# A change to a kernel

A Trainium2 kernel in raw Bass. Each change is traced through the code before it is run; then its result is given, and at the end why.

## The inputs

From the reference program:

~~~python
kernel_name = 'mk_flamingo_gated_d1_seqx_r8_41ea64'
~~~

The reference program's inputs, by name, type and shape:

~~~text
x: float32 [64, 64, 256]
ctx_2048: float32 [64, 64, 256]
mask_1xSxS2_ff0: float32 [1, 64, 64]
g_xattn: float32 [1]
g_ffn: float32 [1]
L0_xattn_Wq: float32 [256, 2048]
L0_xattn_bq: float32 [2048]
L0_xattn_Wk: float32 [256, 512]
L0_xattn_bk: float32 [512]
L0_xattn_Wv: float32 [256, 512]
L0_xattn_bv: float32 [512]
L0_xattn_Wo: float32 [2048, 256]
L0_xattn_qn_w: float32 [128]
L0_xattn_kn_w: float32 [128]
L0_ffn_gate_w: float32 [8, 256]
L0_ffn_expert_fc1: float32 [8, 176, 256]
L0_ffn_expert_fc2: float32 [8, 176, 256]
L0_ffn_expert_proj: float32 [8, 256, 176]
L0_ffn_shared_fc1: float32 [704, 256]
L0_ffn_shared_fc2: float32 [704, 256]
L0_ffn_shared_proj: float32 [256, 704]
L0_ffn_shared_gate_w: float32 [1, 256]
~~~

## The kernel

This version passes the check below. Parts that the changes do not touch are left out, as marked.

~~~python
from contextlib import ExitStack
import numpy as np
import concourse.bass as bass
from concourse import mybir
F32 = mybir.dt.float32
F32R = mybir.dt.float32r
F16 = mybir.dt.float16
BF16 = mybir.dt.bfloat16
U32 = mybir.dt.uint32
I32 = mybir.dt.int32
ACT = mybir.ActivationFunctionType
ALU = mybir.AluOpType
AX = mybir.AxisListType
P = 128
C = 256
KC = C // P
HD = 128
NH = 16
NKV = 4
GQ = NH // NKV
SEQ = 64
BANK = 512
Q8 = 8
QF = NH * HD
KVF = NKV * HD
# ... lines 26 to 28 left out
NE = 8
F_SHARED = 704
F_MOE = 176
SH_CHUNKS = -(-F_SHARED // P)
SH_TAIL = F_SHARED - (SH_CHUNKS - 1) * P
RAW_CHUNKS = 4
HALF_ROWS = P // 2
GROUP = 512
GT = GROUP // P
# ... lines 38 to 42 left out
    eng.matmul(out, stat_hi, mov_lo, start=False, stop=False)
    return eng.matmul(out, stat_lo, mov_hi, start=False, stop=last)
# ... lines 45 to 50 stand in the diff
    return bank.rearrange("p (m f) -> p m f", m=2 * KC), dst[:, c, :, :]
def attention_pass(nc, ins, kept, scratch):
    x_tok = ins["x"].rearrange("b s c -> (b s) c")
    ctx_tok = ins["ctx"].rearrange("b s c -> (b s) c")
    T = x_tok.shape[0] // P
    x1_dram, x2h_dram, x2l_dram = scratch["x1"], scratch["x2h"], scratch["x2l"]
    x2_dram, sorted_x = scratch["x2"], scratch["sorted_x"]
    ident, logits = kept["ident"], kept["logits"]
    ZP = 96
    ZC = sorted_x.shape[0] * C // (T * ZP)
    with ExitStack() as es:
        def sb(name, shape, dt=F32):
            return es.enter_context(nc.sbuf_tensor(name, shape, dt))
        def sem(name):
# ... lines 65 to 71 stand in the diff
        gate_rows = sb("gate_rows", [NE + 1, C])
        gate_t = sb("gate_t", [P, KC, NE + 1])
# ... lines 74 to 87 left out
        qk = sb("qk", [P, QF + KVF])
        sq_junk = sb("sq_junk", [P, QF + KVF], BF16)
# ... lines 90 to 92 left out
        v32 = sb("v32", [P, KVF])
        v_own = sb("v_own", [P, 2, 2, KVF], F32R)
# ... lines 95 to 108 left out
        zeros = sb("zeros", [ZP, ZC])
# ... lines 110 to 129 left out
        proj_done = sem("proj_done")
# ... lines 131 to 149 left out
        raw_fc_in, cleared, x1_out, x2_out = kept["raw_fc_in"], kept["cleared"], kept["x1_out"], kept["x2_out"]
        prep_turned, prep_high, prep_low = kept["prep_turned"], kept["prep_high"], kept["prep_low"]
# ... lines 152 to 158 stand in the diff
        bank_of = (4, 0, 1, 2, 3, 4)
        FIRST_ORDER = (0, 1, 2, 5, 3, 4)
        def weight_piece(w, col, h, l):
            rows = w.rearrange("(k p) n -> p k n", p=P)
            return (h[:, :, col:col + BANK], l[:, :, col:col + BANK], rows[:, :, col % QF:col % QF + BANK])
# ... lines 164 to 166 left out
        wo_rows = ins["Wo"].rearrange("(h p) n -> p h n", p=P)
        pieces = [own_columns(ins["Wk"], 0, wkv_h, wkv_l), weight_piece(ins["Wq"], 0, wq_h, wq_l),
                  weight_piece(ins["Wq"], BANK, wq_h, wq_l), own_columns(ins["Wv"], KVF, wkv_h, wkv_l),
                  weight_piece(ins["Wq"], 2 * BANK, wq_h, wq_l), weight_piece(ins["Wq"], 3 * BANK, wq_h, wq_l)]
# ... lines 171 to 204 left out
        def _(sp):
# ... lines 206 to 219 left out
            load_bias(0, ins["bk"], QF)
            load_piece(1)
            load_bias(1, ins["bq"][0:2 * BANK], 0)
# ... lines 223 to 225 left out
            load_bias(2, ins["bv"], QF + KVF)
            load_tile(0, 1, 1)
            load_bias(3, ins["bq"][2 * BANK:QF], 2 * BANK)
            sp.dma_start(mask[0:SEQ, :], ins["mask"][0, :, :]).then_inc(consts_in, 16)
            sp.dma_start(mask[SEQ:P, :], ins["mask"][0, :, :]).then_inc(consts_in, 16)
            for n, w in enumerate((ins["qn"], ins["kn"])):
                sp.dma_start(norm_rows[:, n, :], w.partition_broadcast(P)).then_inc(consts_in, 16)
                sp.dma_start(norm_cols[:, n:n + 1], w.rearrange("(p a) -> p a", a=1)).then_inc(consts_in, 16)
            sp.dma_start(gate_rows[0:NE, :], ins["gate_w"]).then_inc(consts_in, 16)
            sp.dma_start(gate_rows[NE:NE + 1, :], ins["shared_gate_w"]).then_inc(consts_in, 16)
            for n, g in enumerate((ins["g_xattn"], ins["g_ffn"])):
                sp.dma_start(kept["gates"][:, n:n + 1], g.partition_broadcast(P)).then_inc(consts_in, 16)
            def step(k, p, t):
# ... lines 239 to 241 left out
                    load_tile(*at(k, p, 2), t + 2)
                if isinstance(t, int) and t == 0:
                    for n in range(WO_FIRST, len(pieces)):
                        load_piece(n)
                if isinstance(t, int) and t == T:
                    for c in range(RAW_CHUNKS, SH_CHUNKS):
                        sp.wait_ge(prep_turned, c - RAW_CHUNKS + 1)
                        r = min(P, F_SHARED - c * P)
# ... lines 250 to 255 stand in the diff
                        for f, w in enumerate((ins["shared_fc1"], ins["shared_fc2"])):
                            sp.dma_start(kept["raw_fc"][:, c, f, :], w[c * P:(c + 1) * P, :]).then_inc(raw_fc_in, 16)
                if has(t, 0):
                    sp.dma_start(sorted_x[bass.ds(t * (ZP * ZC // C), ZP * ZC // C), :].rearrange(
                        "(p a) c -> p (a c)", p=ZP), zeros[:, :]).then_inc(cleared, 16)
                    wait_for(sp, x1_ready, t - 1)
                    sp.dma_start(xr[:, p, :], x_tok[bass.ds(t * P, P), :]).then_inc(xr_in[p], 16)
                if has(t, -2):
# ... lines 264 to 268 left out
                    sp.dma_start(x2h_dram[:, :, cols].rearrange("k p n -> p k n"),
                                 x2_h[:, p, :, :].bitcast(F32)).then_inc(x2_out[p], 16)
                    sp.dma_start(x2l_dram[:, :, cols].rearrange("k p n -> p k n"),
                                 x2_l[:, p, :, :].bitcast(F32)).then_inc(x2_out[p], 16)
# ... lines 273 to 344 left out
        def _(act):
# ... lines 346 to 348 left out
            def x_highs(t):
                act.wait_ge(x_turned, t + 1)
                wait_for(act, proj_done, t * 6)
# ... lines 352 to 380 left out
            def step(k, p, t):
# ... lines 382 to 387 left out
                if drain:
                    act.wait_ge(proj_done, 6 * T)
# ... lines 390 to 405 left out
                if has(t, -2):
# ... lines 407 to 411 left out
                    wait_for(act, x2_out[p], pk * 32)
# ... lines 413 to 472 left out
                if first:
                    act.activation(tanh_g[:, :], kept["gates"][:, :], ACT.Tanh).then_inc(gates_done, 1)
            turns(step)(act)
        @block.vector
        def _(dve):
# ... lines 478 to 508 left out
            def add_bias(t, j):
                dve.wait_ge(proj_done, t * 6 + nth(t, j))
# ... lines 511 to 517 left out
                dst = v32[:, :] if j == 5 else qk[:, col:col + BANK]
# ... lines 519 to 539 left out
            dve.memset(zeros[:, :], 0.0).then_inc(zeros_ready, 1)
# ... lines 541 to 582 left out
            def shared_low(n):
                dve.wait_ge(prep_high, n + 1)
                view, high = up_view(work[:, up_bank[n], :], w12_h, n)
                dve.tensor_tensor(up_view(work[:, up_bank[n], :], w12_l, n)[1], view, high, ALU.subtract
                                  ).then_inc(prep_low, 1)
# ... lines 588 to 685 left out
        def _(pe):
            def turn_tile(p, t):
                pe.wait_ge(xn_ready, t + 1)
                for s, src in enumerate((xn[:, :], ct[:, p, :])):
                    for kc in range(KC):
                        at_ = (s * KC + kc) * P
                        ins_ = pe.transpose(turn[:, 1, at_:at_ + P], src[:, kc * P:kc * P + P], ident[:, :])
                ins_.then_inc(x_turned, 1)
            def project(t, j):
# ... lines 695 to 705 left out
                src = 1 if j in (0, 5) else 0
# ... lines 707 to 712 left out
                ins_.then_inc(proj_done, 1)
            def turn_heads(j):
                col = QF if j == 0 else (j - 1) * BANK
                bank = j % 2
# ... lines 717 to 720 left out
            def scores(t, u):
                for pair in range(GQ):
                    h = u * Q8 + 2 * pair
                    g = h // GQ
                    for b in range(2):
                        own = slice(b * SEQ, b * SEQ + SEQ)
                        at_ = (2 * pair + b) * SEQ
# ... lines 728 to 763 left out
            def turn_up(c):
                r = min(P, F_SHARED - c * P)
                for m in range(2 * KC):
                    f, kc = m // KC, m % KC
                    at_ = m * P if r == P else kc * P + f * HALF_ROWS
                    ins_ = pe.transpose(work[:, up_bank[c], at_:at_ + r],
                                        kept["raw_fc"][0:r, c % RAW_CHUNKS, f, kc * P:(kc + 1) * P], ident[0:r, 0:r])
# ... lines 771 to 782 left out
            def step(k, p, t):
# ... lines 784 to 786 left out
                if drain:
                    pe.wait_ge(raw_fc_in, RAW_CHUNKS * 32)
                    pe.wait_ge(proj_taken, 6 * T)
                    for n in range(3):
                        turn_up(n)
# ... lines 792 to 798 stand in the diff
                        turn_probs(t - 1, 0)
                    if has(t, 0):
                        project(t, j)
                    if j == 2 and has(t, -2):
                        pe.wait_ge(xn2_ready, t - 1)
                        for kc in range(KC):
                            ins_ = pe.transpose(yb[:, C + kc * P:C + kc * P + P], xn2[:, p, kc * P:kc * P + P], ident[:, :])
# ... lines 806 to 810 left out
                for u in range(2):
# ... lines 812 to 815 left out
                    if u == 1 and has(t, -2):
                        pe.wait_ge(x2_split, t - 1)
                        for kc in range(KC):
                            ins_ = pe.matmul(yb[:, 0:NE + 1], x2t[:, kc, :], gate_t[:, kc, :],
                                             start=(kc == 0), stop=(kc == KC - 1))
                        ins_.then_inc(lg_done, 1)
                    if has(t, -1):
# ... lines 823 to 825 left out
                        elif u == 0:
                            pe.wait_ge(s_taken, t * 2)
                            pe.wait_ge(prep_low, 2)
# ... lines 829 to 852 left out
def ffn_pass(nc, ins, kept, scratch, out):
    T = kept["logits"].shape[1]
    NG = T // GT
    x1_dram, x2h_dram, x2l_dram = scratch["x1"], scratch["x2h"], scratch["x2l"]
    x2_dram, sorted_x, sorted_y, part_dram = scratch["x2"], scratch["sorted_x"], scratch["sorted_y"], scratch["part"]
    out_tok = out.rearrange("b s c -> (b s) c")
    ident, logits, tanh_g = kept["ident"], kept["logits"], kept["tanh_g"]
    NB = sorted_x.shape[0] // P
    FA, FB = P, F_MOE - P
    F2 = 2 * F_MOE
    HALF = P // 2
    FULL = SH_CHUNKS - 1
    assert SH_TAIL == HALF and FB <= HALF
    BEFORE = NG - 4
# ... lines 867 to 870 left out
    with ExitStack() as es:
        def sb(name, shape, dt=F32):
            return es.enter_context(nc.sbuf_tensor(name, shape, dt))
        def sem(name):
            return es.enter_context(nc.semaphore(name))
        w12_h, w12_l = shared_up(kept["early_w"])
        W12 = SH_CHUNKS * 2 * KC * P
        wp_h = kept["early_w"][:, 2 * W12:2 * W12 + SH_CHUNKS * C].rearrange("p (c n) -> p c n", c=SH_CHUNKS)
# ... lines 879 to 883 left out
        ep_h = ex_all[:, 2 * EX_FC:2 * EX_FC + EX_P].rearrange("p (s n) -> p s n", s=2)
        ep_l = ex_all[:, 2 * EX_FC + EX_P:].rearrange("p (s n) -> p s n", s=2)
# ... lines 886 to 894 stand in the diff
        hit, left = (work2[:, i * T * NE:(i + 1) * T * NE].rearrange("p (t e) -> p t e", e=NE) for i in range(2))
        before = [sb(f"before{i}", [P, T // 2 + T, NE]) for i in range(2)]
# ... lines 897 to 902 left out
        slot = sb("slot", [P, 2, T], U32)
        n_blocks, start_row = sb("n_blocks", [P, NE]), sb("start_row", [P, NE])
# ... lines 905 to 913 stand in the diff
        act_s = sb("act_s", [P, 2, GROUP])
        hid = sb("hid", [P, 2, GROUP])
        hid_h, hid_l = sb("hid_h", [P, 2, GROUP], F32R), sb("hid_l", [P, 2, GROUP], F32R)
        XR = 4
        xrow = sb("xrow", [P, XR, C])
        xb = raw_p[:, 0:4 * C].rearrange("p (m b c) -> p m b c", m=2, b=2)
        yb_sb = raw_p[:, 4 * C:8 * C].rearrange("p (m b c) -> p m b c", m=2, b=2)
        silu_b = raw_p[:, 8 * C:8 * C + 2 * F_MOE].rearrange("p (b c) -> p b c", b=2)
# ... lines 922 to 925 left out
        ht_l = hid_l[:, :, 0:2 * P].rearrange("p m (b f) -> p m b f", b=2)
        ps = es.enter_context(nc.psum_tensor("ps", [P, 8, BANK], F32))
# ... lines 928 to 934 stand in the diff
        route = sem("route")
        route_exp, gate_exp = sem("route_exp"), sem("gate_exp")
# ... lines 937 to 939 left out
        xrow_out = kept["xrow_out"]
        xg_in = [sem(f"xg_in{i}") for i in range(2)]
# ... lines 942 to 955 left out
        y_in = kept["y_in"]
        prep = [("fc", c) for c in range(SH_CHUNKS)]
        prep += [("proj", (c, c + 1)) for c in range(0, SH_CHUNKS, 2)]
        ex_prep = [(e, kind) for e in range(NE) for kind in range(KC + 1)]
        beside = {(2 + m // 2 // SH_CHUNKS, m // 2 % SH_CHUNKS): (m, m + 1) for m in range(0, len(ex_prep), 2)}
        gather_order = [n for pair in zip(range(BEFORE, NG), range(BEFORE)) for n in pair]
        own_tiles, older_tiles = {4: (0, 1), 5: (2, 3)}, {1: (0, 1), 2: (2, 3)}
        order = gather_order[:-2] + [BEFORE - 1, NG - 1]
        jobs = [(n, x1_dram, part_dram, n % 2) for n in range(BEFORE)]
        jobs += [(n, x1_dram if n >= BEFORE else part_dram, out_tok, i % 4) for i, n in enumerate(order)]
        job_of = {n: BEFORE + i for i, n in enumerate(order)}
# ... lines 967 to 970 left out
        def rows_of_hidden(c):
# ... lines 972 to 978 stand in the diff
                if m < FULL:
                    views.append((bank[:, i * C:(i + 1) * C], dst[:, m, :]))
                else:
                    tail = bank[0:HALF, i * C:(i + 1) * C]
                    views.append((tail, dst[HALF:P, m, :] if low else dst[0:HALF, m, :]))
                    if not low:
                        views.append((tail, dst[HALF:P, m, :]))
            return views
        def ex_views(m, low):
            e, kind = ex_prep[m]
            bank = ps[:, PREP + m % 2, :]
            if kind < KC:
                return [(bank[:, 0:F2], (e12_h, e12_l)[low][:, kind, e * F2:(e + 1) * F2])]
            dst = (ep_h, ep_l)[low]
            views = [(bank[0:r, s * C:(s + 1) * C], dst[0:r, s, e * C:(e + 1) * C]) for s, r in ((0, FA), (1, FB))]
            if not low:
                views.append((bank[0:FB, C:2 * C], ep_h[HALF:HALF + FB, 1, e * C:(e + 1) * C]))
# ... lines 996 to 1010 left out
        def attention_stored(eng):
            eng.wait_ge(kept["cleared"], 16 * T)
            for p in range(2):
                eng.wait_ge(kept["x1_out"][p], 16 * T)
                eng.wait_ge(kept["x2_out"][p], 16 * T)
        def load_tokens(queue, n):
            cols = slice(n * GROUP, (n + 1) * GROUP)
            if n >= 2:
                queue.wait_ge(h2_done, (n - 1) * SH_CHUNKS)
            for dst, src in ((xg_h, x2h_dram), (xg_l, x2l_dram)):
                queue.dma_start(dst[:, n % 2, :, :].bitcast(F32), src[:, :, cols].rearrange("k p n -> p k n")
                                ).then_inc(xg_in[n % 2], 16)
        def load_job(queue, j):
            n, src, _, buf = jobs[j]
# ... lines 1025 to 1028 left out
            queue.dma_start(xy_of[buf], src[n * GROUP:(n + 1) * GROUP, :].rearrange("(j p) c -> p j c", p=P)
# ... lines 1030 to 1032 left out
        def store_job(queue, j):
            n, src, dst, buf = jobs[j]
            if src is part_dram:
                queue.wait_ge(finished, (n + 1) * GT)
            else:
                queue.wait_ge(sh_taken, (n + 1) * GT)
            queue.dma_start(dst[n * GROUP:(n + 1) * GROUP, :].rearrange("(j p) c -> p j c", p=P), xy_of[buf]
                            ).then_inc(xy_out[buf], 16)
        def store_half(queue, j, half):
            n, src, dst, buf = jobs[j]
            done = finished if src is part_dram else sh_taken
            queue.wait_ge(done, n * GT + half * 2 + 2)
            row = (n * GT + half * 2) * P
            queue.dma_start(dst[row:row + 2 * P, :].rearrange("(j p) c -> p j c", p=P),
                            xy_of[buf][:, half * 2:half * 2 + 2, :]).then_inc(xy_out[buf], 16)
        def load_fc(queue, c):
            if c >= RAW:
                queue.wait_ge(prep_turned, c - RAW + 1)
            for f, w in enumerate((ins["shared_fc1"], ins["shared_fc2"])):
                queue.dma_start(raw_fc[0:rows_of(c), c % RAW, f, :], w[c * P:c * P + rows_of(c), :]
                                ).then_inc(fc_in[c % RAW], 16)
        def fetch_expert(queue, e):
            for f, w in enumerate((ins["expert_fc1"], ins["expert_fc2"])):
                queue.dma_start(raw_ex[:, e % 2, 0, f, :], w[e, 0:FA, :]).then_inc(ex_in[e % 2], 16)
                queue.dma_start(raw_ex[0:FB, e % 2, 1, f, :], w[e, FA:F_MOE, :]).then_inc(ex_in[e % 2], 16)
        block = es.enter_context(nc.Block())
        @block.sync
        def _(sp):
            def load_rows(t):
# ... lines 1062 to 1070 stand in the diff
            fetch_expert(sp, 1)
            for t in range(XR):
                load_rows(t)
            for kc in range(KC):
                sp.dma_start(raw_ep[:, kc, :].rearrange("p (e f) -> p e f", e=NE),
                             ins["expert_proj"][:, kc * P:(kc + 1) * P, :].rearrange("e p f -> p e f")
                             ).then_inc(ep_in, 16)
            load_tokens(sp, 1)
# ... lines 1079 to 1089 left out
            def step(k, q, m):
# ... lines 1091 to 1093 left out
                if isinstance(m, int) and m == 1:
                    store_job(sp, BEFORE - 1)
                if isinstance(m, int) and m == PAIRS - 2:
                    load_tokens(sp, BEFORE + 1)
# ... lines 1098 to 1123 left out
        def _(pool):
# ... lines 1125 to 1130 left out
            pool.memset(ones[:, :], 1.0).then_inc(consts_made, 1)
# ... lines 1132 to 1149 left out
            for n in gather_order:
                for t in range(n * GT, (n + 1) * GT):
                    for s in range(2):
                        pool.indirect_dma_start(picked[:, t, s, :], None, sorted_y,
                                                bass.IndirectOffsetOnAxis(ap=slot[:, s, t:t + 1], axis=0)
                                                ).then_inc(y_in[NG if n == BEFORE - 1 and t >= (n + 1) * GT - 2 else n], 16)
        @block.scalar
        def _(act):
# ... lines 1158 to 1203 left out
            def step(k, q, m):
                if there(m, 0):
                    act.wait_ge(xb_turned, m + 1)
                    wait_for(act, up_done, m * 2 - 2)
                    act.activation(xbt_h[:, q, :, :], ps[:, 0, :].rearrange("p (b c) -> p b c", b=2), ACT.Copy
                                   ).then_inc(xb_high, 1)
                if there(m, 1):
                    for b in range(2):
                        act.wait_ge(up_done, m * 2 + (b - 1))
                        wait_for(act, b_hidden, m * 2 + (b - 3))
                        act.activation(silu_b[:, b, :], ps[:, 2 + b, 0:F_MOE], ACT.Silu).then_inc(b_silu, 1)
                if there(m, 2):
                    act.wait_ge(b_turned, m - 1)
                    wait_for(act, b_done, m - 3)
                    act.activation(ht_h[:, q, :, :], ps[:, 4, :].rearrange("p (b c) -> p b c", b=2), ACT.Copy
                                   ).then_inc(b_high, 1)
                if there(m, 3):
                    act.wait_ge(b_done, m - 2)
                    wait_for(act, b_out[1 - q], uses(k, q, 2, 3) * 16)
                    act.activation(yb_sb[:, 1 - q, :, :], ps[:, 5, :].rearrange("p (b c) -> p b c", b=2), ACT.Copy
                                   ).then_inc(b_taken, 1)
            pair_steps(step, 2, 2)(act)
            for n in range(BEFORE, NG):
                group(n)
        @block.vector
        def _(dve):
# ... lines 1230 to 1235 left out
            c = SH_CHUNKS - 1
            zeros = [wp_l[0:HALF, c, :].bitcast(F32)]
# ... lines 1238 to 1245 stand in the diff
            wide = lambda t: t.unsqueeze(2).broadcast_to([P, T, NE])
            rank = kept["rank"][:, :].unsqueeze(1).broadcast_to([P, T, NE])
# ... lines 1248 to 1259 left out
                link(dve.tensor_reduce(col["top2"][:, :], left[:, :, :], AX.X, ALU.max))
            def both_hits():
# ... lines 1262 to 1268 stand in the diff
                elif n == 2:
                    without_first()
                elif n == 3:
                    find(left[:, :, :], col["top2"])
# ... lines 1273 to 1287 stand in the diff
                link(dve.reciprocal(col["sig"][:, :], col["sinv"][:, :]))
                link(dve.tensor_scalar(sgate[:, :], col["sig"][:, :], tanh_g[:, 1:2], None, ALU.mult))
# ... lines 1290 to 1296 left out
                link(dve.tensor_tensor(gain[:, 1, :], gain[:, 0, :], col["second"][:, :], ALU.mult))
            own = ps[:, PREP, 0:T * NE].rearrange("p (t e) -> p t e", e=NE)
# ... lines 1299 to 1304 stand in the diff
                link(dve.tensor_tensor(before[1 - i][:, T // 2:, :], a[:, T // 2:, :],
                                       a[:, T // 2 - reach:T // 2 - reach + T, :], ALU.add))
# ... lines 1307 to 1314 left out
            def start_rows():
                link(dve.tensor_copy(blocks[0][:, NE // 2:], n_blocks[:, :]))
                reach, i = 1, 0
                while reach < NE:
                    a = blocks[i]
                    link(dve.tensor_tensor(blocks[1 - i][:, NE // 2:], a[:, NE // 2:],
                                           a[:, NE // 2 - reach:NE // 2 - reach + NE], ALU.add))
                    reach, i = reach * 2, 1 - i
# ... lines 1323 to 1335 left out
            def experts_of_blocks():
                link(dve.tensor_tensor(of_block[:, :, :], block_no[:, :].unsqueeze(2).broadcast_to([P, NB, NE - 1]),
                                       ends[:, 0:NE - 1].unsqueeze(1).broadcast_to([P, NB, NE - 1]), ALU.is_ge))
                link(dve.tensor_reduce(expert_f[:, :], of_block[:, :, :], AX.X, ALU.add))
# ... lines 1340 to 1357 stand in the diff
                    shared_gates()
                    experts_of_blocks()
                elif (n, c) == (0, 5):
# ... lines 1361 to 1366 left out
            def add_picked(n, tiles):
# ... lines 1368 to 1370 left out
                dve.wait_ge(y_in[n], (GT if n == BEFORE - 1 else 2 * GT) * 16)
                if n == BEFORE - 1 and GT - 1 in tiles:
                    dve.wait_ge(y_in[NG], GT * 16)
                for s in range(2):
                    for i in tiles:
                        t = n * GT + i
# ... lines 1377 to 1381 left out
                            ins_.then_inc(picked_step, 1)
                        else:
# ... lines 1384 to 1389 stand in the diff
                    dve.wait_ge(h2_done, m + 1)
                    dve.wait_ge(silu_done, m + 1)
# ... lines 1392 to 1394 left out
                    dve.tensor_tensor(hid[rows, c % 2, :], ps[rows, straight, :], act_s[rows, c % 2, :], ALU.mult
# ... lines 1396 to 1399 left out
                    for m in beside.get((n, c), ()):
                        dve.wait_ge(ex_high, m + 1)
                        for (src, lo), (_, hi) in zip(ex_views(m, 1), ex_views(m, 0)):
                            ins_ = dve.tensor_tensor(lo, src, hi, ALU.subtract)
                        ins_.then_inc(ex_low, 1)
                    if n > BEFORE and c in older_tiles:
                        add_picked(n - BEFORE - 1, older_tiles[c])
                    if n >= BEFORE and c == 4:
                        add_picked(n, own_tiles[c])
                low(n, SH_CHUNKS - 1)
                if n >= BEFORE:
                    add_picked(n, own_tiles[SH_CHUNKS - 1])
                if n == NG - 1:
                    add_picked(BEFORE - 1, (0, 1))
                if n != BEFORE - 1:
                    close(n, j)
                if n == NG - 1:
                    add_picked(BEFORE - 1, (2, 3))
            def close(n, j):
                xy_n = xy_of[jobs[j][3]]
                loaded(dve, j)
                if n >= BEFORE:
                    dve.wait_ge(second_step, (n - BEFORE + 1) * GT)
                dve.wait_ge(h_through, (n + 1) * SH_CHUNKS)
                for i in range(GT):
                    dve.scalar_tensor_tensor(
                        xy_n[:, i, :], ps[:, ACC + i // 2, (i % 2) * C:(i % 2 + 1) * C],
                        sgate[:, n * GT + i:n * GT + i + 1], xy_n[:, i, :], ALU.mult, ALU.add
                    ).then_inc(sh_taken, 1)
            for n in range(BEFORE):
                group(n, n)
            def step(k, q, m):
                if there(m, 0):
                    dve.wait_ge(xb_high, m + 1)
                    dve.tensor_tensor(xbt_l[:, q, :, :], ps[:, 0, :].rearrange("p (b c) -> p b c", b=2),
                                      xbt_h[:, q, :, :], ALU.subtract).then_inc(xb_low, 1)
                if isinstance(m, int) and m == 1:
                    close(BEFORE - 1, BEFORE - 1)
                if there(m, 1):
                    wait_for(dve, b_turned, m - 2)
                    for b in range(2):
                        dve.wait_ge(b_silu, m * 2 + (b - 1))
                        dve.tensor_tensor(hb_tok[:, 1 - q, b, 0:F_MOE], ps[:, 2 + b, F_MOE:F2], silu_b[:, b, :], ALU.mult)
                        dve.tensor_tensor(hb_tok[:, 1 - q, b, P + HALF:P + HALF + FB], ps[:, 2 + b, F_MOE + P:F2],
                                          silu_b[:, b, P:F_MOE], ALU.mult).then_inc(b_hidden, 1)
                if there(m, 2):
                    turned = ps[:, 4, :].rearrange("p (b c) -> p b c", b=2)
# ... lines 1447 to 1451 left out
            for n in range(BEFORE, NG):
# ... lines 1453 to 1465 stand in the diff
                pe.wait_ge(hits_ready, 1)
                pe.wait_ge(consts_made, 4)
                hits = hit[:, :, :].rearrange("p t e -> p (t e)")
                pe.matmul(ps[:, PREP, 0:T * NE], ones[:, :], hits, start=True, stop=True)
# ... lines 1470 to 1477 stand in the diff
                        continue
                    for kc in range(KC):
                        ins_ = three_products(pe, ps[:, 2 * (c % 2) + f, :], w12_h[:, c, f * KC + kc, :],
                                              w12_l[:, c, f * KC + kc, :], xg_h[:, n % 2, kc, :], xg_l[:, n % 2, kc, :],
                                              kc == 0, kc == KC - 1)
# ... lines 1483 to 1488 stand in the diff
                    pe.wait_ge(b_low, PAIRS)
                    pe.wait_ge(b_taken, PAIRS)
                for j in range(GT):
                    dst = ps[:, ACC + j // 2, (j % 2) * C:(j % 2 + 1) * C]
                    cols = slice(j * P, (j + 1) * P)
                    pe.matmul(dst, hid_h[:, c % 2, cols], wp_h[:, c, :], start=c == 0 and j % 2 == 0, stop=False,
                              skip_group_check=True)
                    ins_ = pe.matmul(dst, hid_h[:, c % 2, cols], wp_l[:, c, :], start=False, stop=c == FULL,
                                     skip_group_check=True)
                    if c < FULL:
                        ins_ = pe.matmul(dst, hid_l[:, c % 2, cols], wp_h[:, c, :], start=False, stop=False,
                                         skip_group_check=True)
                ins_.then_inc(h_through, 1)
            def turn_expert(m):
# ... lines 1503 to 1507 left out
                bank = ps[:, PREP + m % 2, :]
                if kind < KC:
                    pe.wait_ge(ex_in[e % 2], (e // 2 + 1) * 64)
                    for f in range(2):
                        for s, r in ((0, FA), (1, FB)):
                            ins_ = pe.transpose(bank[:, f * F_MOE + s * FA:f * F_MOE + s * FA + r],
                                                raw_ex[0:r, e % 2, s, f, kind * P:(kind + 1) * P], ident[0:r, 0:r])
                else:
                    pe.wait_ge(ep_in, 32)
                    for s, r in ((0, FA), (1, FB)):
                        for kc in range(KC):
                            f0 = e * F_MOE + s * FA
                            ins_ = pe.transpose(bank[0:r, s * C + kc * P:s * C + (kc + 1) * P],
                                                raw_ep[:, kc, f0:f0 + r], ident[:, :])
# ... lines 1522 to 1532 stand in the diff
                        down(n - 1, SH_CHUNKS - 2)
# ... lines 1534 to 1539 left out
            for n in range(BEFORE):
# ... lines 1541 to 1549 left out
            def step(k, q, m):
                if q == 0:
                    load_experts(k, m)
                if there(m, 0):
                    pe.wait_ge(xb_in[q % 2], uses(k, q, PE_PAIRS, 0) * 16 + 16)
                    wait_for(pe, xb_low, m)
                    for b in range(2):
                        for kc in range(KC):
                            ins_ = pe.transpose(ps[:, 0, b * C + kc * P:b * C + (kc + 1) * P],
                                                xb[:, q % 2, b, kc * P:(kc + 1) * P], ident[:, :])
                    ins_.then_inc(xb_turned, 1)
                if isinstance(m, int) and m < 2:
                    down(BEFORE - 1, SH_CHUNKS - 2 + m)
# ... lines 1563 to 1573 left out
                if there(m, 2):
                    if isinstance(m, int) and m == 2:
                        pe.wait_ge(sh_taken, BEFORE * GT)
                    pe.wait_ge(b_hidden, m * 2 - 2)
                    wait_for(pe, b_low, m - 2)
                    for b in range(2):
                        for i in range(2):
                            at_ = b * 2 * P + i * P
# ... lines 1582 to 1586 left out
                if there(m, 3):
# ... lines 1588 to 1590 left out
                    for b in range(2):
                        cols = bass.ds(experts[0][2 * q + b] * C, C)
                        dst = ps[:, 5, b * C:(b + 1) * C]
                        tail = ht_h[:, r, b, P:2 * P]
                        three_products(pe, dst, ht_h[:, r, b, 0:P], ht_l[:, r, b, :], ep_h[:, 0, cols],
                                       ep_l[:, 0, cols], True, False)
                        pe.matmul(dst, tail, ep_h[:, 1, cols], start=False, stop=False)
                        ins_ = pe.matmul(dst, tail, ep_l[:, 1, cols], start=False, stop=True)
# ... lines 1599 to 1601 left out
            for n in range(BEFORE, NG):
                group(n)
def flamingo_block(nc, x, ctx_2048, mask, g_xattn, g_ffn, Wq, bq, Wk, bk, Wv, bv, Wo, qn_w, kn_w, gate_w,
                   expert_fc1, expert_fc2, expert_proj, shared_fc1, shared_fc2, shared_proj, shared_gate_w, out):
    B, S, _ = x.shape
    N = B * S
    ins = dict(x=x, ctx=ctx_2048, mask=mask, g_xattn=g_xattn, g_ffn=g_ffn, Wq=Wq, bq=bq, Wk=Wk, bk=bk, Wv=Wv,
               bv=bv, Wo=Wo, qn=qn_w, kn=kn_w, gate_w=gate_w, expert_fc1=expert_fc1, expert_fc2=expert_fc2,
               expert_proj=expert_proj, shared_fc1=shared_fc1, shared_fc2=shared_fc2, shared_proj=shared_proj,
               shared_gate_w=shared_gate_w)
    scratch = dict(
        x1=nc.dram_tensor("x1_scratch", [N, C], F32, kind="Internal").ap(),
        x2h=nc.dram_tensor("x2h_scratch", [KC, P, N], F32, kind="Internal").ap(),
        x2l=nc.dram_tensor("x2l_scratch", [KC, P, N], F32, kind="Internal").ap(),
# ... lines 1616 to 1620 left out
    with ExitStack() as es:
        kept = {name: es.enter_context(nc.sbuf_tensor(name, shape, F32)) for name, shape in (
            ("ident", [P, P]), ("logits", [P, N // P, NE + 1]), ("gates", [P, 2]), ("tanh_g", [P, 2]),
            ("rank", [P, NE]), ("raw_fc", [P, RAW_CHUNKS, 2, C]))}
# ... lines 1625 to 1630 stand in the diff
        kept["xrow_out"] = [es.enter_context(nc.semaphore(f"xrow_out{i}")) for i in range(4)]
        attention_pass(nc, ins, kept, scratch)
        ffn_pass(nc, ins, kept, scratch, out)
# ... lines 1634 to 1638 left out
def kernel(**inputs):
# ... lines 1640 to 1649 left out
    for i, (shape, dtype) in enumerate(_OUTS):
# ... lines 1651 to 1655 left out
~~~

## The check

Each version is built for the chip and then run in the instruction-level simulator with its race detector on. The run must end, and the outputs must be finite and agree with the reference within bounds. A version can fail by a data race, a semaphore race, a deadlock, NaN or inf, wrong values, a read of memory that it has not written, or a refusal by the build. The simulator fills memory that was never written with NaN and refuses most reads of bytes that still belong to an earlier tile.

## Change 1, to the kernel above

~~~diff
--- before.py
+++ after.py
@@ -45,6 +45,12 @@
 def shared_up(early_w):
     n = SH_CHUNKS * 2 * KC * P
     return [early_w[:, i * n:(i + 1) * n].rearrange("p (c m f) -> p c m f", c=SH_CHUNKS, m=2 * KC) for i in range(2)]
+def early_proj(stage):
+    return stage[:, 0:KC * F_SHARED].rearrange("p (k f) -> p k f", k=KC)
+def token_buffers(early_kv):
+    n = 2 * KC * GROUP
+    return [early_kv[:, i * n:(i + 1) * n].rearrange("p (b k n) -> p b k n", b=2, k=KC) for i in range(2)]
+EARLY_LOADS = SH_CHUNKS * 2 + 3
 def up_view(bank, dst, c):
     if c == SH_CHUNKS - 1:
         return bank[:, 0:KC * P].rearrange("p (k f) -> p k f", k=KC), dst[:, c, 0:KC, :]
@@ -65,7 +71,8 @@
             return es.enter_context(nc.semaphore(name))
         wq_h, wq_l = (kept["early_w"][:, i * KC * QF:(i + 1) * KC * QF].rearrange("p (k n) -> p k n", k=KC)
                       for i in range(2))
-        wkv_h, wkv_l = sb("wkv_h", [P, KC, 2 * KVF], F32R), sb("wkv_l", [P, KC, 2 * KVF], F32R)
+        wkv_h, wkv_l = (kept["early_kv"][:, i * KC * 2 * KVF:(i + 1) * KC * 2 * KVF].rearrange("p (k n) -> p k n", k=KC)
+                        for i in range(2))
         wo_h, wo_l = sb("wo_h", [P, NH, C], F32R), sb("wo_l", [P, NH, C], F32R)
         bias = sb("bias", [P, QF + 2 * KVF])
         mask = sb("mask", [P, SEQ])
@@ -152,7 +159,7 @@
         w12_h, w12_l = shared_up(kept["early_w"])
         up_bank = (0, 1, 4, 0, 1, 2)
         half = KC * BANK
-        stage = es.enter_context(nc.sbuf_tensor("stage", [P, QF], F32))
+        stage = kept["stage"]
         raw_fc = kept["raw_fc"][:, :, :, :].rearrange("p r f c -> p (r f c)")
         slots = [stage[:, 0:half], stage[:, half:], raw_fc[:, 0:half], raw_fc[:, half:], qk[:, half:QF]]
         ACT_NORM = 3
@@ -250,6 +257,14 @@
                         for f, w in enumerate((ins["shared_fc1"], ins["shared_fc2"])):
                             sp.dma_start(kept["raw_fc"][0:r, c - RAW_CHUNKS, f, :], w[c * P:c * P + r, :]
                                          ).then_inc(raw_fc_in, 16)
+                    sp.dma_start(early_proj(kept["stage"]), ins["shared_proj"].rearrange("(k p) f -> p k f", p=P)
+                                 ).then_inc(raw_fc_in, 16)
+                    sp.wait_ge(proj_done, 6 * T)
+                    for parity in range(2):
+                        sp.wait_ge(x2_out[parity], GT // 2 * 32)
+                    for dst, src in zip(token_buffers(kept["early_kv"]), (x2h_dram, x2l_dram)):
+                        sp.dma_start(dst[:, 0, :, :].bitcast(F32), src[:, :, 0:GROUP].rearrange("k p n -> p k n")
+                                     ).then_inc(raw_fc_in, 16)
                 if isinstance(t, int) and t == T - 2:
                     sp.wait_ge(raw_l, len(pieces))
                     for c in range(RAW_CHUNKS):
@@ -792,7 +807,7 @@
                 if end:
                     for n in range(3, SH_CHUNKS):
                         if n == RAW_CHUNKS:
-                            pe.wait_ge(raw_fc_in, SH_CHUNKS * 32)
+                            pe.wait_ge(raw_fc_in, EARLY_LOADS * 16)
                         turn_up(n)
                 for j in FIRST_ORDER if first else range(6):
                     if j == 5 and has(t, -1):
@@ -886,9 +901,9 @@
         picked = ex_all[:, 0:T * 2 * C].bitcast(F32).rearrange("p (t s c) -> p t s c", t=T, s=2)
         raw_fc, RAW = kept["raw_fc"], RAW_CHUNKS
         raw_ex = raw_fc[:, :, :, :].rearrange("p (r s) f c -> p r s f c", s=2)
-        raw_p = sb("raw_p", [P, KC * (F_SHARED + NE * F_MOE)])
-        raw_sp = raw_p[:, 0:KC * F_SHARED].rearrange("p (k f) -> p k f", k=KC)
-        raw_ep = raw_p[:, KC * F_SHARED:].rearrange("p (k f) -> p k f", k=KC)
+        raw_p = sb("raw_p", [P, KC * NE * F_MOE])
+        raw_sp = early_proj(kept["stage"])
+        raw_ep = raw_p[:, :].rearrange("p (k f) -> p k f", k=KC)
         small = [P, T, NE]
         weight, pick1, pick2, place = (sb(n, small) for n in ("weight", "pick1", "pick2", "place"))
         work2 = sb("work2", [P, 2 * T * NE])
@@ -905,9 +920,9 @@
         of_block = work2[:, 0:NB * (NE - 1)].rearrange("p (b e) -> p b e", e=NE - 1)
         expert_f = sb("expert_f", [P, NB])
         expert = sb("expert", [P, LAG + NB], I32)
-        below, ones = sb("below", [P, P]), sb("ones", [P, P])
+        below, ones = (kept["stage"][:, KC * F_SHARED + i * P:KC * F_SHARED + (i + 1) * P] for i in range(2))
         row_steps, block_no = sb("row_steps", [P, T]), sb("block_no", [P, NB])
-        xg_h, xg_l = sb("xg_h", [P, 2, KC, GROUP], F32R), sb("xg_l", [P, 2, KC, GROUP], F32R)
+        xg_h, xg_l = token_buffers(kept["early_kv"])
         xy = sb("xy", [P, 2, GT, C])
         xy_of = [xy[:, 0, :, :], xy[:, 1, :, :]]
         xy_of += [raw_fc[:, 2 * i:2 * i + 2, :, :].rearrange("p r f c -> p (r f) c") for i in range(2)]
@@ -928,7 +943,7 @@
         ACC, PREP = 4, 6
         fc_in = [sem(f"fc_in{i}") for i in range(RAW)]
         ex_in = [sem(f"ex_in{i}") for i in range(2)]
-        sp_in, ep_in = sem("sp_in"), sem("ep_in")
+        ep_in = sem("ep_in")
         zeroed, consts_made = sem("zeroed"), sem("consts_made")
         prep_turned, prep_high, prep_low = kept["prep_turned"], kept["prep_high"], kept["prep_low"]
         ex_turned, ex_high, ex_low = sem("ex_turned"), sem("ex_high"), sem("ex_low")
@@ -972,7 +987,7 @@
             return slice(0, P) if c < FULL else slice(HALF, P)
         def prep_views(n, low):
             kind, c = prep[n]
-            bank = ps[:, 4 + n - SH_CHUNKS, :]
+            bank = ps[:, 3 + n - SH_CHUNKS, :]
             dst = (wp_h, wp_l)[low]
             views = []
             for i, m in enumerate(c):
@@ -1062,9 +1077,7 @@
                 if t >= XR:
                     sp.wait_ge(xrow_out[t % XR], t // XR * 32)
                 sp.dma_start(xrow[:, t % XR, :], x2_dram[t * P:(t + 1) * P, :]).then_inc(xrow_in[t % XR], 16)
-            sp.dma_start(raw_sp, ins["shared_proj"].rearrange("(k p) f -> p k f", p=P)).then_inc(sp_in, 16)
             attention_stored(sp)
-            load_tokens(sp, 0)
             load_job(sp, 0)
             sp.wait_ge(prep_turned, SH_CHUNKS)
             fetch_expert(sp, 0)
@@ -1238,8 +1251,6 @@
             zeros += [hb_tok[:, m, :, F_MOE:2 * P] for m in range(2)]
             zeros += [b[:, 0:T // 2, :] for b in before] + [b[:, 0:NE // 2] for b in blocks]
             zeros += [expert[:, 0:LAG].bitcast(F32)]
-            for z in zeros:
-                dve.memset(z, 0.0).then_inc(zeroed, 1)
             for e in range(NE):
                 dve.memset(kept["rank"][:, e:e + 1], float(NE - e)).then_inc(zeroed, 1)
             n_zeroed = len(zeros) + NE
@@ -1262,7 +1273,7 @@
                 dve.tensor_tensor(hit[:, :, :], pick1[:, :, :], pick2[:, :, :], ALU.add).then_inc(hits_ready, 1)
             def picks(n):
                 if n == 0:
-                    dve.wait_ge(zeroed, n_zeroed)
+                    dve.wait_ge(zeroed, NE)
                     find(expert_logits, col["top1"])
                 elif n == 1:
                     choose(pick1)
@@ -1273,15 +1284,15 @@
                 elif n == 4:
                     choose(pick2)
                     both_hits()
-            for n in range(3):
+            for n in range(5):
                 picks(n)
+            for z in zeros:
+                dve.memset(z, 0.0).then_inc(zeroed, 1)
             for n in range(SH_CHUNKS, len(prep)):
                 dve.wait_ge(prep_high, n + 1)
                 for (src, low), (_, high) in zip(prep_views(n, 1), prep_views(n, 0)):
                     ins_ = dve.tensor_tensor(low, src, high, ALU.subtract)
                 ins_.then_inc(prep_low, 1)
-            picks(3)
-            picks(4)
             def shared_gates():
                 dve.wait_ge(gate_exp, 1)
                 link(dve.tensor_scalar(col["sinv"][:, :], col["sig"][:, :], 1.0, None, ALU.add))
@@ -1299,6 +1310,7 @@
             under = ps[:, PREP + 1, 0:T * NE].rearrange("p (t e) -> p t e", e=NE)
             def take_counts():
                 dve.wait_ge(counted, 1)
+                dve.wait_ge(zeroed, n_zeroed)
                 link(dve.tensor_copy(before[0][:, T // 2:, :], own))
             def add_tiles(reach, i):
                 a = before[i]
@@ -1340,18 +1352,9 @@
                 dve.tensor_copy(expert[:, LAG:LAG + NB], expert_f[:, :]).then_inc(experts_ready, 1)
             def routing(n, c):
                 if (n, c) == (0, 0):
-                    take_counts()
-                    add_tiles(1, 0)
-                    add_tiles(2, 1)
-                elif (n, c) == (0, 1):
-                    add_tiles(4, 0)
-                    add_tiles(8, 1)
-                    add_tiles(16, 0)
                     count_blocks()
-                elif (n, c) == (0, 2):
                     start_rows()
                     places()
-                elif (n, c) == (0, 3):
                     place_of(0, pick1)
                     slots()
                 elif (n, c) == (0, 4):
@@ -1384,6 +1387,9 @@
                             ins_.then_inc(second_step if n >= BEFORE else finished, 1)
                 steps_done[0] += len(tiles)
             steps_done = [0]
+            take_counts()
+            for i, reach in enumerate((1, 2, 4, 8, 16)):
+                add_tiles(reach, i % 2)
             def group(n, j):
                 for c in range(SH_CHUNKS):
                     m = n * SH_CHUNKS + c
@@ -1453,13 +1459,13 @@
                 group(n, job_of[n])
         @block.tensor
         def _(pe):
-            pe.wait_ge(sp_in, 16)
+            pe.wait_ge(kept["raw_fc_in"], EARLY_LOADS * 16)
             for n in range(SH_CHUNKS, len(prep)):
                 for i, m in enumerate(prep[n][1]):
                     r = rows_of(m)
                     for kc in range(KC):
                         at_ = i * C + kc * P
-                        ins_ = pe.transpose(ps[0:r, 4 + n - SH_CHUNKS, at_:at_ + P], raw_sp[:, kc, m * P:m * P + r],
+                        ins_ = pe.transpose(ps[0:r, 3 + n - SH_CHUNKS, at_:at_ + P], raw_sp[:, kc, m * P:m * P + r],
                                             ident[:, :])
                 ins_.then_inc(prep_turned, 1)
             def count_hits():
@@ -1470,8 +1476,10 @@
                 pe.matmul(ps[:, PREP + 1, 0:T * NE], below[:, :], hits, start=True, stop=True).then_inc(counted, 1)
             def up(n, c, parts=(0, 1)):
                 m = n * SH_CHUNKS + c
-                if c == 0 and 0 in parts:
-                    pe.wait_ge(xg_in[n % 2], (n // 2 + 1) * 32)
+                if c == 0 and 0 in parts and n > 0:
+                    pe.wait_ge(xg_in[n % 2], ((n + 1) // 2) * 32)
+                if (n, c) == (0, 1):
+                    pe.wait_ge(prep_low, SH_CHUNKS + 1)
                 wait_for(pe, h_done, m - 1)
                 for f, done in enumerate((h1_done, h2_done) if c < FULL else (h2_done,)):
                     if f not in parts:
@@ -1483,6 +1491,9 @@
                     ins_.then_inc(done, 1)
             def down(n, c):
                 pe.wait_ge(hid_low, n * SH_CHUNKS + (c + 1))
+                if (n, c) == (0, 0):
+                    pe.wait_ge(prep_low, len(prep))
+                    pe.wait_ge(zeroed, NE + 3)
                 if c == 0:
                     wait_for(pe, sh_taken, n * GT)
                 if (n, c) == (BEFORE, 0):
@@ -1522,11 +1533,10 @@
                 ins_.then_inc(ex_turned, 1)
             def group(n):
                 for c in range(SH_CHUNKS):
-                    up(n, c, (1,) if (n, c) == (BEFORE, 0) else (0, 1))
                     if (n, c) == (0, 0):
-                        pe.wait_ge(prep_low, len(prep))
-                        pe.wait_ge(zeroed, 4)
+                        up(n, c, (0,))
                         count_hits()
+                    up(n, c, (1,) if c == 0 and n in (0, BEFORE) else (0, 1))
                     for m in beside.get((n, c), ()):
                         turn_expert(m)
                     if c == 0 and n not in (0, BEFORE):
@@ -1625,6 +1635,8 @@
         kept.update({name: es.enter_context(nc.semaphore(name)) for name in ("raw_fc_in", "cleared")})
         kept.update({name: [es.enter_context(nc.semaphore(f"{name}{i}")) for i in range(2)]
                      for name in ("x1_out", "x2_out")})
+        kept["stage"] = es.enter_context(nc.sbuf_tensor("stage", [P, QF], F32))
+        kept["early_kv"] = es.enter_context(nc.sbuf_tensor("early_kv", [P, 2 * KC * 2 * KVF], F32R))
         kept["early_w"] = es.enter_context(nc.sbuf_tensor("early_w", [P, 2 * KC * QF], F32R))
         kept.update({name: es.enter_context(nc.semaphore(name)) for name in ("prep_turned", "prep_high", "prep_low")})
         kept["y_in"] = [es.enter_context(nc.semaphore(f"y_in{i}")) for i in range(N // P // GT + 1)]
~~~

### Trace

1. Hunks in order.
 - Helpers: `early_proj` (stage 0:1408), `token_buffers` (two halves of `early_kv`), `EARLY_LOADS` = 6*2+3 = 15.
 - `wkv_h/l` become views of `kept["early_kv"]`; `stage` moves to `kept`.
 - SP at t == T: three new DMAs (shared_proj, x2h, x2l of group 0) on `raw_fc_in`, with waits on `proj_done` and `x2_out`.
 - PE in the `end` step waits 240 instead of 192.
 - FFN: `raw_p` shrinks to 2816 elements, `raw_sp` moves to stage, `raw_ep` starts at `raw_p` 0, `below`/`ones` move into stage, `xg_h/l` into `early_kv`, `sp_in` is gone.
 - Prep banks move from 4,5,6 to 3,4,5.
 - SP drops its proj load and `load_tokens(sp, 0)`.
 - DVE: rank memsets come before the zeros; all five picks precede the zeros and the prep lows; counting and tile sums precede group 0; routing is regrouped.
 - PE: changed waits on `raw_fc_in`, `xg_in`, `prep_low`, `zeroed`; `count_hits` sits between the two halves of up(0,0).
 - `kept` gains `stage` and `early_kv`.

2. Shapes. `wkv` is KC*2*KVF = 2*1024 = 2048 elements each; `early_kv` is 2*2*1024 = 4096. `token_buffers` has n = 2*2*512 = 2048, so h is 0:2048 and l is 2048:4096. Stage has 2048: proj 0:1408, below 1408:1536, ones 1536:1664. All fit and are disjoint. The dtype is F32R for wkv and xg as before, and the DMA bitcasts to F32 on the SBUF side, as `load_tokens` does.

3. Does the early proj DMA overwrite weights still in stage? Stage holds raw pieces through `slots`. SP passed `sp.wait_ge(raw_l, len(pieces))` at t == T-2, which precedes t == T in its own stream, and that wait already guards the `raw_fc` half of the same slots. A low part subtracts the high part, so both reads are behind it. Closed by that line.

4. Does the token DMA overwrite `wkv` while PE reads it? `project` ends in `ins_.then_inc(proj_done, 1)`, six per tile, and SP waits 6*T, the final total. PE matmuls complete in program order, as the Trainium skill's TensorE page states. The piece conversions precede the projections that read them. Closed.

5. Are the x2 rows stored? Group 0 is tiles 0..3, two per parity, two DMAs of 16 each: 64 = `GT // 2 * 32`. Could tile 4 fill the count for tile 2? The skill's DMA page warns that DMAs in flight sharing a semaphore do this. Here ACT's `wait_for(act, x2_out[p], pk * 32)` makes the buffer's next use follow the full count, so tile 4's stores are issued only after 64 is reached. The value is unambiguous.

6. `raw_fc_in`. The T-2 loads give 8*16 = 128, met by PE's drain wait. Chunks 4 and 5 wait for `prep_turned` 1 and 2, so they follow PE's 128 wait; they reach 192. The three new DMAs follow in SP order: 240. Every later PE wait is 240 = 15*16, the full total. No wait can be met by a wrong subset.

7. Deadlock in the attention tail? PE needs 240 before `turn_up(4)`. SP needs `prep_turned` 2, supplied by `turn_up(0..2)` in the drain, `proj_done` 6*T, supplied earlier, and `x2_out` of old tiles. None needs the `end` step. SP's pending x2 store of tile T-2 comes after these waits, and none of them needs it. Closed.

8. Pool writes `ones` and `below` in stage during the FFN block while PE transposes `raw_sp`. The columns are disjoint (1408 onward against 0:1408). Old raw pieces there were consumed before T-2's wait. `count_hits` still waits `consts_made` 4.

9. Prep banks. n = 6,7,8 map to 3,4,5. up(0,0) writes banks 0 and 1; `count_hits` writes 6 and 7, no longer a prep bank, so dropping its `prep_low` wait is sound. up(0,1) writes banks 2 and 3; it waits `prep_low` 7, meaning n = 6 in bank 3 is subtracted, and ACT's high read precedes that through `prep_high`. down(0,0) writes ACC banks 4 and 5 and waits `prep_low` 9 = `len(prep)`. Both drains are covered, and `start=` at c == 0 resets the bits.

10. `zeroed`. Line numbers place `zeros` fully in view: wp_l, hb_tok x2, before x2, blocks x2, expert = 8 items. Rank now gives 1..8, wp_l 9, hb_tok 10 and 11. PE's NE+3 = 11 covers wp_l and hb_tok. Is `before` cleared before use? `take_counts` waits `n_zeroed` = 16, which also covers blocks and expert. The picks need rank only, at 8.

11. Can DVE hang in `take_counts`? It waits for `counted`, which needs `hits_ready` (picks(4), earlier on DVE), constants, and up(0,0) part 0, whose `wait_for(pe, h_done, -1)` asks nothing of DVE. The prep lows come earlier on DVE and need ACT's highs of PE transposes issued before up. No cycle.
 Order of `link` operations: picks 0..4, take_counts, tiles 1,2,4,8,16 with i = 0,1,0,1,0, count_blocks, start_rows, places: identical to before, so a numbered wait on `route` keeps its meaning. The last sum still lands in `before[1]`.

12. Tokens in FFN. n = 0 has no `xg_in` wait; PE's initial 240 covers it. n = 1: `xg_in[1]` 32. n = 2: 3//2 = 1, so 32, the first load on `xg_in[0]`. n = 3: 64. n = 4: 64. n = 7: 4*32 = 128. All match the loads per parity. `load_tokens(2)` waits `h2_done` 6, the end of group 0's readers, with h2 still counted six times. Splitting up(0,0) gives h1 once and h2 once, so counts hold.

13. `raw_p`. xb is 0:1024, yb_sb 1024:2048, silu_b 2048:2400, within 2816. New overlap: xb used to lie over `raw_sp`, now over `raw_ep` with kc = 0, experts 0..5. Are those read before the first xb load? `turn_expert` reads them in groups 2 and 3 through m = 17. The first xb loads and their waits are in lines left out (1079 to 1089), so an order is neither shown nor refuted. Some wait near that point is expected, but it is not printed. yb_sb and silu_b are written after `up_done`, behind all of PE's `turn_expert` calls.

14. Space. FFN change: +8192 +16384 -16384 (xg) -5632 (raw_p) -1024 (below, ones) = +1536 bytes. Attention is unchanged. The total cannot be formed.

15. Weighing. All printed counts, banks and handovers close. The riskiest visible new access, the token DMA over `wkv`, is closed by `sp.wait_ge(proj_done, 6 * T)`. The remaining doubt is xb over `raw_ep`, a possible data race resting on omitted lines, and the small growth in space. The forecast is a pass.

Verdict before the run: it passes the check (chance of passing: 77 in 100).

### Result

The version passed the check.

## Why change 1 passed

A near version failed with a semaphore race:

~~~text
SemaphoreRace: PE (I-4197) waits for semaphore $100 raw_fc_in >= 128, which can be met by SP (I-220) (incremented it to 16), SP (I-221) (incremented it to 32), SP (I-222) (incremented it to 48), SP (I-223) (incremented it to 64), SP (I-224) (incremented it to 80), SP (I-225) (incremented it to 96), SP (I-226) (incremented it to 112), SP (I-227) (incremented it to 128) and also by SP (I-223) (incremented it to 64), SP (I-224) (incremented it to 80), SP (I-225) (incremented it to 96), SP (I-226) (incremented it to 112), SP (I-227) (incremented it to 128), SP (I-247) (incremented it to 144), SP (I-250) (incremented it to 160), SP (I-251) (incremented it to 176): on hardware the wait may pass af [cut]
~~~

From that version to this one:

~~~diff
--- before.py
+++ after.py
@@ -252,12 +252,4 @@
                         load_piece(n)
                 if isinstance(t, int) and t == T:
-                    sp.wait_ge(proj_done, 6 * T)
-                    sp.dma_start(early_proj(kept["stage"]), ins["shared_proj"].rearrange("(k p) f -> p k f", p=P)
-                                 ).then_inc(raw_fc_in, 16)
-                    for parity in range(2):
-                        sp.wait_ge(x2_out[parity], GT // 2 * 32)
-                    for dst, src in zip(token_buffers(kept["early_kv"]), (x2h_dram, x2l_dram)):
-                        sp.dma_start(dst[:, 0, :, :].bitcast(F32), src[:, :, 0:GROUP].rearrange("k p n -> p k n")
-                                     ).then_inc(raw_fc_in, 16)
                     for c in range(RAW_CHUNKS, SH_CHUNKS):
                         sp.wait_ge(prep_turned, c - RAW_CHUNKS + 1)
@@ -266,4 +258,12 @@
                             sp.dma_start(kept["raw_fc"][0:r, c - RAW_CHUNKS, f, :], w[c * P:c * P + r, :]
                                          ).then_inc(raw_fc_in, 16)
+                    sp.dma_start(early_proj(kept["stage"]), ins["shared_proj"].rearrange("(k p) f -> p k f", p=P)
+                                 ).then_inc(raw_fc_in, 16)
+                    sp.wait_ge(proj_done, 6 * T)
+                    for parity in range(2):
+                        sp.wait_ge(x2_out[parity], GT // 2 * 32)
+                    for dst, src in zip(token_buffers(kept["early_kv"]), (x2h_dram, x2l_dram)):
+                        sp.dma_start(dst[:, 0, :, :].bitcast(F32), src[:, :, 0:GROUP].rearrange("k p n -> p k n")
+                                     ).then_inc(raw_fc_in, 16)
                 if isinstance(t, int) and t == T - 2:
                     sp.wait_ge(raw_l, len(pieces))
~~~

The place most easily broken is the count on `raw_fc_in`. PE's drain step waits `pe.wait_ge(raw_fc_in, RAW_CHUNKS * 32)`, 128, meant for the eight weight loads issued at `t == T - 2`. The change puts three more increments on that semaphore.

The passing version issues them after the loop holding `sp.wait_ge(prep_turned, c - RAW_CHUNKS + 1)`. In the attention pass PE's increment of `prep_turned`, on a line left out, belongs to `turn_up`, which PE first calls behind its 128 wait; the other increments of it by PE come later, in the FFN pass. None of the three can therefore count towards 128. The remaining `raw_fc_in` waits ask for `EARLY_LOADS * 16`, 240, which is the total of 8 + 4 + 3 loads.

In the near version the three loads stood ahead of that loop. Their waits, on `proj_done` and `x2_out`, say nothing about the eight weight loads. The message shows the result: 128 can be met by I-220 to I-227, or by I-223 to I-227 with I-247, I-250 and I-251, five plus three. I-220 to I-222, likely both loads of chunk 0 and the first of chunk 1, could still be in flight when PE transposes `raw_fc`.

The rule comes from the message: a wait must not be reachable by different sets of increments. The Trainium skill's DMA page gives the hardware reason: DMAs in flight that share a semaphore can fill each other's count. A run on a chip: not run.

The trace in hindsight. The forecast was right. Step 6 decided it: "Chunks 4 and 5 wait for `prep_turned` 1 and 2, so they follow PE's 128 wait", then the three new DMAs "follow in SP order: 240". Recounted: 128 + 64 + 48 = 240. Step 15 named the copy over `wkv` as riskiest, but the near run failed on the count closed in step 6.

The pass settles, for the simulator, step 13's doubt about `xb` over `raw_ep`, whose ordering lines are left out, and step 14's space doubt, whose total was not formed. Steps 3, 5 and 7 also leaned on left-out increments of `raw_l`, on ACT's use of `pk`, and on the `prep_turned` increment in `turn_up`.

To carry over. When a prefetch adds DMA increments to a semaphore that already has a partial-count wait, check that the new DMAs are issued only after something that proves that wait has passed, such as a semaphore the waiting engine raises behind it, or only after the increments that the wait counts. Waits that merely protect the destination buffer do not prove this.
